# A change to a kernel

A Trainium2 kernel in raw Bass for eight cores. Each change is traced through the code before it is run; then its result is given, and at the end why.

## The inputs

From the reference program:

~~~python
kernel_name = 'mk_metaformer_d1_conv_nchw384_0df0a3'
~~~

The reference program's inputs, by name, type and shape, before any split over the cores:

~~~text
x: float32 [8, 384, 32, 32]
L0_conv_qkv_w: float32 [384, 1152]
L0_conv_qkv_b: float32 [1152]
L0_conv_proj_w: float32 [384, 384]
L0_conv_proj_b: float32 [384]
L0_conv_mlp_w1: float32 [2, 192]
L0_conv_mlp_b1: float32 [192]
L0_conv_mlp_w2: float32 [192, 8]
L0_conv_mlp_b2: float32 [8]
L0_ffn_W1: float32 [1536, 384]
L0_ffn_b1: float32 [1536]
L0_ffn_W2: float32 [384, 1536]
L0_ffn_b2: float32 [384]
~~~

## The kernel

This version passes the check below. Parts that the changes do not touch are left out, as marked.

~~~python
from contextlib import ExitStack
import concourse.bass as bass
from concourse import mybir
F32 = mybir.dt.float32
F16 = mybir.dt.float16
ALU = mybir.AluOpType
ACT = mybir.ActivationFunctionType
AX_X = mybir.AxisListType.X
P = 128
B, C, HT, WD = 8, 384, 32, 32
CORES = B
N = HT * WD
KC = C // P
HEADS = 8
D = C // HEADS
PAIRS = HEADS // 2
SEAT = P // 2
NT = N // P
RT = P // WD
HALF = N // 2
# ... lines 21 to 23 left out
FF = 4 * C
FK = FF // P
# ... lines 26 to 33 left out
PITCH = 2 * HT
PTS = 2 * HT * PITCH
ROW = (HT + NT * RT - RT - 1) * PITCH + WD
TCH = PTS // HALF
TDY = HALF // PITCH
# ... lines 39 to 43 left out
QH, QL, KH, KL = range(4)
FOLD = C // 2
BLOCK = 4
FOLD_TO = FOLD // 16
LOT = 6
LOTS = [[(0, r + n, c) for n in range(LOT)] for r in range(0, FK, LOT) for c in range(KC)]
LOTS += [[(1, r, c + n) for n in range(LOT // KC) for r in range(KC)] for c in range(0, FK, LOT // KC)]
SIGNS = (FK, FF // HALF * KC)
LOTS1 = sum(lot[0][0] == 0 for lot in LOTS)
LAST = UNITS - 1
def order(text):
    steps = []
    for word in text.split():
        kind = word.rstrip("0123456789.")
        steps.append((kind, *(int(n) for n in word[len(kind):].split(".") if n)))
# ... lines 59 to 84 left out
    norm1.1.1 norm1.1.2 rest1.1.1 fa5.0 rest1.1.2 fa6.0 fa7.0 fa8.0 fa9.0 fa10.0 fa11.0 fa0.1 fa1.1 fa2.1 fa3.1
    fa4.1 fa5.1 fa6.1 fa7.1 fa8.1 fa9.1 fa10.1 fa11.1""")
ACT_ORDER = order("""
    qk0.0 qk1.0 qk0.1 ct0 s0.1 e0.0 e0.2 qk1.1 e0.3 s0.4 e0.1 ct1 e0.5 e0.6 qk0.2 e0.4 e0.7 s1.1 e1.0 e1.2 e1.1
    qk1.2 s1.4 sums0 e1.3 e1.5 ct2 e1.4 qk0.3 e1.6 s2.1 e2.0 lift e1.7 e2.2 qk1.3 e2.3 s2.4 e2.1 ct3 e2.5 e2.4
    parts0 e2.6 e2.7 s3.1 sums1 e3.0 s3.4 e3.2 e3.1 sums2 e3.3 ct4 parts1 e3.5 e3.4 e3.7 e3.6 s4.1 e4.2 e4.0 s4.4
    sums3 e4.3 sign0.0 e4.1 sign0.1 sign0.2 sign0.3 sign0.4 sign0.5 e4.5 sign0.6 e4.4 ct5 sign0.7 e4.6 sign0.8 e4.7
    sign0.9 sign0.10 sign0.11 s5.1 e5.0 sums4 lot0 parts2 e5.2 lot1 e5.1 s5.4 lot2 e5.3 ct6 e5.5 lot3 lot4 e5.4
    parts3 e5.6 lot5 e5.7 s6.1 e6.0 e6.2 s6.4 e6.3 sums5 e6.1 sign1.0 sign1.1 e6.5 sign1.2 e6.4 sign1.3 ct7 parts4
    sign1.4 e6.6 sign1.5 sign1.6 sign1.7 sign1.8 split e6.7 s7.1 sums6 e7.2 e7.0 lot6 parts5 e7.1 s7.4 e7.3 parts6
    e7.5 e7.4 lot7 lot8 square1.0.0 e7.6 square1.0.1 square1.0.2 e7.7 lot9 sums7 lot10 lot11 var1.0 parts7 high1.0.0
    high1.0.1 high1.0.2 fa0.0 fa1.0 square1.1.0 square1.1.1 fa2.0 square1.1.2 fa3.0 fa4.0 var1.1 fa5.0 fa6.0 fa7.0
    high1.1.0 high1.1.1 high1.1.2 fa8.0 fa9.0 fa10.0 fa11.0 fa0.1 fa1.1 fa2.1 fa3.1 fa4.1 fa5.1 fa6.1 fa7.1 fa8.1
    fa9.1 fa10.1 fa11.1""")
POOL_ORDER = order("""
# ... lines 100 to 114 stand in the diff
    for step in FIRST + PE_ORDER + LATE:
        if step[0] not in WITH_TILE:
            continue
        small = step in (("ot", LAST), ("rb", LAST)) or step[0] in ("mean", "var", "rstd") and step[1:] == (1, 1)
        slot = RING + count[1] % 2 if small else count[0] % RING
        places[("qk", *step[1:]) if step[0] == "qkh" else step] = (slot, uses[slot])
        uses[slot] += 1
        count[small] += 1
    return places
PLACE = ring_places()
def metaformer(nc, x, qkv_w, qkv_b, proj_w, proj_b, mlp_w1, mlp_b1, mlp_w2, mlp_b2, W1, b1, W2, b2, live_in, out):
    x_v = x.rearrange("(k p) h w -> p k (h w)", p=P)
    out_v = out.rearrange("(k p) h w -> p k (h w)", p=P)
    tab = nc.dram_tensor("tab", (HEADS, PTS), F32, kind="Internal").ap()
    es = ExitStack()
    def sbuf(name, shape, dt=F32):
        return es.enter_context(nc.sbuf_tensor(name, shape, dt))
    def sem(name):
        return es.enter_context(nc.semaphore(name))
    with es:
        program(nc, sbuf, sem, es, x_v, out_v, tab, qkv_w, qkv_b, proj_w, proj_b, mlp_w1, mlp_b1, mlp_w2, mlp_b2,
                W1, b1, W2, b2, live_in)
def program(nc, sbuf, sem, es, x_v, out_v, tab, qkv_w, qkv_b, proj_w, proj_b, mlp_w1, mlp_b1, mlp_w2, mlp_b2,
            W1, b1, W2, b2, live_in):
    ident, mean_w = (sbuf(n, [P, P]) for n in ("ident", "mean_w"))
    idh = sbuf("idh", [P, P], F16)
    pick = sbuf("pick", [P, 2])
    eps = sbuf("eps", [P, 2])
    t = sbuf("t", [P, KC, N])
    xn = sbuf("xn", [P, 2, KC, N], F16)
    bias = sbuf("bias", [P, 2, 2, ROW])
    room = sbuf("room", [P, 7680])
    qk = sbuf("qk", [P, QBUF, 4, N], F16)
    v = sbuf("v", [P, NT, HEADS, SEAT])
    zp = sbuf("zp", [P, Z, 2, HALF])
    xo = sbuf("xo", [P, PAIRS, N])
    quot = sbuf("quot", [P, HALF])
    bv = quot[:, 0:C]
    std, rstd = (sbuf(n, [P, NT]) for n in ("std", "rstd"))
    cm = sbuf("cm", [P, 2, 2 * HT2])
    ct = sbuf("ct", [2 * HT2, 2, P], F16)
    rc, sums = (sbuf(n, [P, 2, HT2]) for n in ("rc", "sums"))
    qkb, qkb_in, qkb_cs = (sbuf(n, [P, 2 * PAIRS]) for n in ("qkb", "qkb_in", "qkb_cs"))
# ... lines 158 to 164 stand in the diff
    prod = [sbuf(f"prod{i}", [P, rows[i], GROUPS]) for i in range(2)]
    part = sbuf("part", [P, FK, FOLD_TO])
    rs, rm, live = ([sbuf(f"{n}{i}", [P, rows[i]]) for i in range(2)] for n in ("rs", "rm", "live"))
    gs, gm = ([sbuf(f"{n}{i}", [P, GROUPS]) for i in range(2)] for n in ("gs", "gm"))
    def f16(flat, cols):
        return flat.bitcast(F16).rearrange("p (k n) -> p k n", n=cols)
    QKC = 2 * HEADS * SEAT
    WC = QKC + C
    wh = f16(room[:, 0:KC * WC // 2], WC)
    wl = f16(room[:, KC * WC // 2:KC * WC], WC)
    wtmp = room[:, KC * WC:KC * (WC + 3 * C)].rearrange("p (k n) -> p k n", n=3 * C)
    raw_cols, cols = FK * C, (C, FF)
    raw = [room[:, 0:raw_cols].rearrange("p (k n) -> p k n", n=n) for n in cols]
    sg = [xn[:, :, :, :].rearrange("p s k n -> p (s k n)")[:, 0:raw_cols].rearrange("p (k n) -> p k n", n=n)
# ... lines 179 to 181 left out
    w2t = f16(room[:, PAIRS * C:PAIRS * C + FK * C // 2], C)
    made = bias[:, 1, :, :].rearrange("p h n -> p (h n)")
# ... lines 184 to 186 left out
    CH = 2 * HALF
# ... lines 188 to 191 left out
    tab_s = zp_flat[:, 4 * N:4 * N + 2 * HALF].rearrange("p (r n) -> p r n", r=2)
# ... lines 193 to 206 left out
    xs = [[zp_flat[:, KC * N + f * HALF:KC * N + (f + 1) * HALF] for f in range(2)],
          [room[:, PAIRS * C + FK * C // 2:raw_cols][:, 0:HALF]] * 2]
    fold = xn[:, :, :, :].rearrange("p s k n -> p (s k n)").bitcast(F32)[:, raw_cols // 2:raw_cols // 2 + BLOCK * FOLD]\
        .rearrange("p (k n) -> p k n", n=FOLD)
    y = bias[:, :, :, :].rearrange("p s h n -> p (s h n)")[:, 0:FK * N].rearrange("p (f k n) -> p k f n", f=2, n=HALF)
    y2 = xo
    NV = NT * HEADS * SEAT // HALF
    h = [(v_flat[:, n * HALF:(n + 1) * HALF] if n < NV else qk_flat[:, (n - NV) * HALF:(n - NV + 1) * HALF])
         .bitcast(F16).rearrange("p (s n) -> p s n", s=2) for n in range(2 * FK)]
    ring = [es.enter_context(nc.psum_tensor(f"ring{i}", [P, 2 * HALF], F32)) for i in range(RING)]
    acc = es.enter_context(nc.psum_tensor("acc", [P, 2, HALF], F32))
    tiles = [*ring, *(acc[:, f, :] for f in range(2))]
    ready = [sem(f"ready{i}") for i in range(len(tiles))]
    free = [sem(f"free{i}") for i in range(len(tiles))]
    names = ("iotas", "pads", "consts", "masks", "mlp_in", "mlp2_in", "wqkv_in", "qkb_in_s", "late_in", "flag_in",
             "coord", "hid_ready", "tab_ready", "tab_made", "tab_out", "lifted", "wh_ready", "wl_ready", "qkb_ready",
             "pool_added", "xc_ready", "sq_ready", "xs_ready", "sqs_ready", "rstd_ready", "folded", "xn_ready",
             "xh_ready", "xl_pool", "xl_dve", "qh_ready", "ones", "p_ready", "pv_done", "osb_ready", "sums_in",
             "rc_ready", "chain", "gsums", "signs", "idh_ready", "wp_pads", "wp_in", "wp_lifted", "wp_high", "wp_low",
# ... lines 226 to 232 stand in the diff
    pre_ready = [sem(f"pre_ready{i}") for i in range(2)]
    raw_in = [sem(f"raw_in{i}") for i in range(2)]
    bias_in = [sem(f"bias_in{p}") for p in range(PAIRS)]
    max_in = [sem(f"max_in{i}") for i in range(2)]
    def taken(eng, tile):
        slot, c = PLACE[tile]
        eng.wait_ge(free[slot], c + 1)
        if slot >= RING and c == 0:
            eng.wait_ge(S["osb_ready"], UNITS - 1 + slot - RING)
        return tiles[slot], ready[slot]
    def filled(eng, tile):
        slot, c = PLACE[tile]
        eng.wait_ge(ready[slot], c + 1)
        return tiles[slot], free[slot]
    def read(eng, tile):
        slot, c = PLACE[tile]
        eng.wait_ge(free[slot], c + 2)
    def backwards(a):
        return bass.AP(a.tensor, a.offset + a.shape[1] - 1, [list(a.ap[0]), [-1, a.shape[1]]])
    def half(f):
        return slice(f * HALF, (f + 1) * HALF)
    def unit(u):
        return u // 2, u % 2
    def seat(hh):
        return slice(hh * SEAT, (hh + 1) * SEAT)
    def rows_of(a, at, heads, lines):
        dims = [list(d) for d in a.ap]
        return bass.AP(a.tensor, a.offset + at, [*dims[:heads], [PITCH, lines], [1, WD]])
# ... lines 261 to 263 left out
    def score_bias(u, j):
        p, f = unit(u)
        return rows_of(bias[:, p % 2, :, :], (RT * j + (HT // 2) * (1 - f)) * PITCH, 2, HT // 2)
    def max_bias(u, hh, i):
        p, f = unit(u)
        return rows_of(bias[:, p % 2, hh, :], (HT - RT - RT * (HT2 * f + i)) * PITCH, 1, HT)
# ... lines 270 to 275 left out
    def remainder(eng, ops, ln, f, k, done):
        n = (2 * ln + f) * KC + k
        eng.wait_ge(S["xh_ready"], n + 1)
        ops.tensor_tensor(xn[:, 1, k, half(f)], xc[ln][:, k, half(f)], xn[:, 0, k, half(f)], ALU.subtract)\
            .then_inc(S[done], 1)
    FOLDS = FK // BLOCK * 5
# ... lines 282 to 295 left out
    def load_bias(eng, p, parts):
        for r in parts:
            src = bass.AP(tab.tensor, tab.offset + 2 * p * PTS + r * PITCH, [[1, WD], [PTS, 2], [1, ROW]])
            eng.dma_start(bias[r * WD:(r + 1) * WD, p % 2, :, :], src).then_inc(bias_in[p], 16)
    @block.sync
    def _(sp):
        def load_weights(i):
            if i < 2:
                if i == 1:
                    sp.wait_ge(S["signs"], FK)
                else:
                    for step in (("qk", 1, 3), ("v", NT // 2 - 1)):
                        read(sp, step)
                sp.wait_ge(max_in[1], 32 * (2 + i))
                sp.dma_start(raw[i], (W1, W2)[i].rearrange("(k p) n -> p k n", p=P)).then_inc(raw_in[i], 16)
                return
            sp.wait_ge(S["wp_pads"], 1)
            for hh in range(2):
                sp.dma_start(wp[SEAT * hh:SEAT * hh + D, :, :],
                             proj_w.rearrange("(p t d) n -> t d p n", t=2, d=D)[hh]).then_inc(S["wp_in"], 16)
        with nc.allow_non_contiguous_dma(reason="biases by partition"):
            for k in range(2):
                sp.dma_start(w1c[:, k, :], mlp_w1[k].rearrange("(a p) -> p a", a=2)).then_inc(S["mlp_in"], 16)
            sp.dma_start(b1c, mlp_b1.rearrange("(a p) -> p a", a=2)).then_inc(S["mlp_in"], 16)
            for k in range(KC):
                sp.dma_start(t[:, k, :], x_v[:, k, :]).then_inc(x_in[k], 16)
            sp.wait_ge(S["pads"], 2)
            sp.dma_start(w2p[:, :, 0:HEADS], mlp_w2.rearrange("(a p) n -> p a n", a=2)).then_inc(S["mlp2_in"], 16)
            for c in range(RT):
                sp.dma_start(b2c[c * 32:c * 32 + HEADS, :], mlp_b2.rearrange("(p a) -> p a", a=1))\
                    .then_inc(S["mlp2_in"], 16)
            sp.dma_start(wtmp, qkv_w.rearrange("(k p) n -> p k n", p=P)).then_inc(S["wqkv_in"], 16)
            sp.wait_ge(S["qkb_pads"], 1)
            for hh in range(2):
                at = qkv_b[hh * D:hh * D + 1]
                sp.dma_start(qkb_in[SEAT * hh:SEAT * hh + D, :],
                             bass.AP(at.tensor, at.offset, [[1, D], [2 * D, 2 * PAIRS]])).then_inc(S["qkb_in_s"], 16)
            sp.dma_start(bv, qkv_b[2 * C:3 * C].rearrange("(a n) -> a n", a=1).to_broadcast([P, C]))\
                .then_inc(S["bv_in"], 16)
            sp.wait_ge(S["tab_ready"], 2)
            for c in range(RT):
                sp.dma_start(tab.rearrange("h (r c n) -> c h r n", r=2, c=RT)[c], tab_s[c * 32:c * 32 + HEADS, :, :])\
                    .then_inc(S["tab_out"], 16)
            sp.wait_ge(S["tab_out"], 16 * RT)
            load_bias(sp, 0, range(RT // 2))
            load_bias(sp, 1, range(RT))
        with nc.allow_non_contiguous_dma(reason="biases by partition"):
            sp.dma_start(pb[:, :], proj_b.rearrange("(k p) -> p k", p=P)).then_inc(S["late_in"], 16)
            sp.dma_start(b1s[:, :], b1.rearrange("(k p) -> p k", p=P)).then_inc(S["late_in"], 16)
            sp.dma_start(b2s[:, :], b2.rearrange("(k p) -> p k", p=P)).then_inc(S["late_in"], 16)
            sp.dma_start(flag[:, :], live_in.to_broadcast([P, 1])).then_inc(S["flag_in"], 16)
        def next_bias(p):
            u = 2 * p - 3
            for j in range(NT):
                if (u, j) not in POOLED:
                    read(sp, ("s", u, j))
            sp.wait_ge(S["pool_added"], sum(at <= (u, NT - 1) for at in POOLED))
            load_bias(sp, p, range(RT))
        next_bias(2)
        load_weights(0)
# ... lines 356 to 366 stand in the diff
    def _(pool):
        nc.gpsimd.iota(steps_y[:, 0:PITCH], [[-1, PITCH]], base=HT - 1, channel_multiplier=0,
                       allow_small_or_imprecise_dtypes=True).then_inc(S["iotas"], 1)
        nc.gpsimd.memset(w2p, 0.0).then_inc(S["pads"], 1)
        nc.gpsimd.memset(b2c, 0.0).then_inc(S["pads"], 1)
        nc.gpsimd.memset(mean_w[:, :], 1.0 / C).then_inc(S["consts"], 1)
        nc.gpsimd.memset(eps[:, 0:1], 1e-6).then_inc(S["consts"], 1)
        nc.gpsimd.memset(eps[:, 1:2], 1e-5).then_inc(S["consts"], 1)
        nc.gpsimd.memset(qkb_in[:, :], 0.0).then_inc(S["qkb_pads"], 1)
        n = 0
        def shape(tile, base, pattern, step, fill=1.0, op=ALU.not_equal):
            nonlocal n
            if n:
                pool.wait_ge(S["masks"], n)
            nc.gpsimd.affine_select(out=tile, in_=tile, compare_op=op, fill=fill, base=base, pattern=pattern,
# ... lines 382 to 396 left out
        for s, (k, a) in enumerate(PARTS):
# ... lines 398 to 401 left out
            src, high, rest = weight_views(k, a)
            nc.gpsimd.tensor_tensor(rest, src, high, ALU.subtract).then_inc(S["wl_ready"], 1)
        pool.wait_ge(S["tab_made"], TCH)
        nc.gpsimd.memset(v[:, :, :, D:], 1.0).then_inc(S["ones"], 1)
        for i, g in enumerate((G1, G2)):
# ... lines 407 to 410 left out
        def fold_rows(i, block):
            nonlocal folds
            pool.wait_ge(raw_in[i], 16)
            at = slice(block * BLOCK, (block + 1) * BLOCK)
            src, n = raw[i].rearrange("p k (b n) -> p (k b) n", n=C)[:, at, :], FOLD
            while n >= FOLD_TO:
# ... lines 417 to 420 left out
                to = fold[:, :, 0:n] if n > FOLD_TO else part[:, at, :]
                nc.gpsimd.tensor_tensor(to, src[:, :, 0:n], src[:, :, n:2 * n], ALU.add).then_inc(S["folded"], 1)
                src, n, folds = fold, n // 2, folds + 1
        def clear_pads():
            for j in range(NT):
                if (3, j) not in POOLED:
                    read(pool, ("s", 3, j))
# ... lines 428 to 432 left out
            p, f = unit(u)
            pool.wait_ge(S["xo_high"], u + 1)
            nc.gpsimd.tensor_tensor(xo_parts[:, p, f, 1, :], quot[:, :], xo_parts[:, p, f, 0, :], ALU.subtract)\
                .then_inc(S["xo_low"], 1)
        def add_bias(u, j):
            read(pool, ("s", u, j))
            pool.wait_ge(bias_in[u // 2], 16 * RT)
            scores = lines(probs(u, j))
            nc.gpsimd.tensor_tensor(scores, scores, score_bias(u, j), ALU.add).then_inc(S["pool_added"], 1)
        def rest(ln, f, k):
            remainder(pool, nc.gpsimd, ln, f, k, "xl_pool")
        does = {"pads": clear_pads, "split": split_rest, "parts": quotients_rest, "s": add_bias, "fold": fold_rows,
                "rest": rest}
        for kind, *at in POOL_ORDER:
# ... lines 447 to 453 stand in the diff
    def _(pe):
        def table_chunk(c):
            pe.wait_ge(S["hid_ready"], c + 1)
            g = 32 * (c % RT)
            for a in range(2):
                last = nc.tensor.matmul(acc[g:g + 32, c // RT, :], w2p[:, a, :], hid[c][:, a, :], start=a == 0,
                                        stop=a == 1)
            last.then_inc(S["tab_made"], 1)
        def means(ln, f):
            buf, done = taken(pe, ("mean", ln, f))
            pe.wait_ge(S["xs_ready"], (2 * ln + f + 1) * (KC - 1))
            nc.tensor.matmul(buf[:, 0:HALF], mean_w[:, :], xs[ln][f], start=True, stop=True).then_inc(done, 1)
        def variances(ln, f):
            buf, done = taken(pe, ("var", ln, f))
            pe.wait_ge(S["sqs_ready"], (2 * ln + f + 1) * (KC - 1))
            for i in range(HT2):
                at = f * HALF + i * P
                last = nc.tensor.matmul(buf[:, i:i + 1], sq[ln][:, 0, at:at + P], mean_w[:, 0:1], start=True, stop=True)
            last.then_inc(done, 1)
        def spread_rstd(ln, f):
            buf, done = taken(pe, ("rstd", ln, f))
            pe.wait_ge(S["rstd_ready"], 2 * ln + f + 1)
            for i in range(HT2):
                c = f * HT2 + i
                last = nc.tensor.matmul(buf[:, i * P:(i + 1) * P], rstd[:, c:c + 1].to_broadcast([P, P]), ident[:, :],
                                        start=True, stop=True)
            last.then_inc(done, 1)
# ... lines 481 to 484 left out
        def project_qk(s, p, f):
            buf, done = taken(pe, ("qk", s, p)) if f == 0 else (tiles[PLACE["qk", s, p][0]], ready[PLACE["qk", s, p][0]])
            at = (s * PAIRS + p) * P
            for n, (w, x_s, k) in enumerate(terms):
# ... lines 489 to 494 left out
                last = nc.tensor.matmul(buf[:, half(f)], w[:, k, at:at + P], xn[:, x_s, k, half(f)],
                                        start=n == 0, stop=n == len(terms) - 1)
            if f == 1:
                last.then_inc(done, 1)
# ... lines 499 to 502 left out
        def project_v(n2):
            buf, done = taken(pe, ("v", n2))
# ... lines 505 to 508 left out
            for e in range(2):
                at = (2 * n2 + e) * P
                for n, (w, s, k) in enumerate(terms):
                    last = nc.tensor.matmul(buf[:, e * HALF:e * HALF + C], xn[:, s, k, at:at + P], w[:, k, QKC:WC],
                                            start=n == 0, stop=n == len(terms) - 1)
            last.then_inc(done, 1)
        def max_scores(u, n):
# ... lines 516 to 519 left out
            buf, done = taken(pe, ("m", u, n))
            at = N - (f * HT2 + i + 1) * P
            for e in range(2):
                last = nc.tensor.matmul(buf[:, half(e)], qk[seat(hh), p, QH, at:at + P], qk[seat(hh), p, KH, half(e)],
                                        start=True, stop=True)
            last.then_inc(done, 1)
        def turn_maxima(u):
            buf, done = taken(pe, ("ct", u))
            read(pe, ("m", u, NT - 1))
            nc.tensor.transpose(buf[0:2 * HT2, 0:P], cm[:, u % 2, :], ident[:, :]).then_inc(done, 1)
        def scores(u, j):
            p, f = unit(u)
            buf, done = taken(pe, ("s", u, j))
            if j == 0:
                for side in range(2):
                    read(pe, ("qk", side, p))
                pe.wait_ge(max_in[u % 2], 32 * (u // 2 + 1))
            for n, (keys, queries) in enumerate(((KH, QH), (KH, QL), (KL, QH))):
                for hh in range(2):
                    last = nc.tensor.matmul(buf[:, half(hh)], qk[seat(hh), p, keys, j * P:(j + 1) * P],
                                            qk[seat(hh), p, queries, half(1 - f)], start=n == 0, stop=n == 2)
            last.then_inc(done, 1)
        def values(u, j):
# ... lines 543 to 545 left out
            if first:
                if u == 0:
                    pe.wait_ge(S["ones"], 1)
                    pe.wait_ge(S["tab_ready"], 2)
                    read(pe, ("v", NT // 2 - 1))
                if u >= 2:
                    pe.wait_ge(S["osb_ready"], u - 1)
            for hh in range(2):
                last = nc.tensor.matmul(acc[SEAT * hh:SEAT * (hh + 1), f, :], v[:, j, 2 * p + hh, :],
                                        zp[:, (u * NT + j) % Z, hh, :], start=first, stop=last_one)
            last.then_inc(S["pv_done"], 1)
        def turn_sums(u):
            p, f = unit(u)
            buf, done = taken(pe, ("ot", u))
            pe.wait_ge(S["osb_ready"], u + 1)
            for i in range(HT2):
                last = nc.tensor.matmul(buf[:, 2 * i:2 * i + 2], xo[:, p, f * HALF + i:(f + 1) * HALF:HT2], pick[:, :],
                                        start=True, stop=True)
            last.then_inc(done, 1)
        def spread_sums(u):
            buf, done = taken(pe, ("rb", u))
            read(pe, ("ot", u)) if u == LAST else pe.wait_ge(S["rc_ready"], u + 1)
            for i in range(HT2):
                for hh in range(2):
                    last = nc.tensor.matmul(buf[SEAT * hh:SEAT * (hh + 1), i:HALF:HT2],
                                            rc[:, hh, i:i + 1].to_broadcast([P, SEAT]), ident[:, :],
                                            start=True, stop=True)
            last.then_inc(done, 1)
        def group_sums(i):
            buf, done = taken(pe, ("gsum", i))
            pe.wait_ge(S["gsums"], i + 1)
            nc.tensor.matmul(buf[:, 0:GROUPS], mean_w[:, :], gs[i][:, :], start=True, stop=True).then_inc(done, 1)
        def turn_lot(q):
            buf, done = taken(pe, ("lot", q))
# ... lines 580 to 584 left out
            for n, (_, r, c) in enumerate(LOTS[q]):
                last = nc.tensor.transpose(dst[:, n * P:(n + 1) * P], sg[i][:, r, c * P:(c + 1) * P], idh[:, :])
            last.then_inc(done, 1)
        def project_out(step, m, f, pairs):
            buf, done = taken(pe, (step, m, f))
# ... lines 590 to 592 left out
            for p in pairs:
                for n, (w, part) in enumerate(((wph, 0), (wpl, 0), (wph, 1))):
                    last = nc.tensor.matmul(buf[:, 0:HALF], w[:, p, m * P:(m + 1) * P], xo_parts[:, p, f, part, :],
                                            start=p == pairs[0] and n == 0, stop=p == pairs[-1] and n == 2)
            last.then_inc(done, 1)
# ... lines 598 to 601 left out
        def first_layer(o, f):
            buf, done = taken(pe, ("fa", o, f))
            if o == f == 0:
                read(pe, ("lot", LOTS1 - 1))
            for s in range(2):
                for k in range(KC):
                    if o == s == 0:
                        pe.wait_ge(S["xh_ready"], (2 + f) * KC + k + 1)
                    elif o == k == 0:
                        normalised(1, f)
                    last = nc.tensor.matmul(buf[:, 0:HALF], w1t[:, k, o * P:(o + 1) * P], xn[:, s, k, half(f)],
                                            start=s == 0 and k == 0, stop=s == 1 and k == KC - 1)
            last.then_inc(done, 1)
        def spread_max(s):
            buf, done = taken(pe, ("gam", s))
# ... lines 617 to 630 stand in the diff
        def keep_clock(n):
            for _ in range(n):
                nc.tensor.matmul(acc[:, 0, 0:P], mean_w[:, :], mean_w[:, :], start=True, stop=True)
        pe.wait_ge(S["consts"], 3)
        pe.wait_ge(S["mlp2_in"], 16 * (RT + 1))
        for c in range(TCH):
            table_chunk(c)
        for f in range(2):
            means(0, f)
        for f in range(2):
            variances(0, f)
        pe.wait_ge(S["masks"], 4)
        for f in range(2):
            spread_rstd(0, f)
        does = {"qkh": project_first, "qk": project_second, "v": project_v, "m": max_scores, "ct": turn_maxima, "s": scores, "pv": values,
                "ot": turn_sums, "rb": spread_sums, "gsum": group_sums, "lot": turn_lot, "pa": project_most,
                "pb": project_last, "fa": first_layer, "mean": means, "var": variances, "rstd": spread_rstd}
        for kind, *at in PE_ORDER:
            does[kind](*at)
# ... lines 650 to 658 stand in the diff
        def square(ln, f, k):
            if k < KC - 1:
                act.wait_ge(S["xc_ready"], (2 * ln + f) * (KC - 1) + k + 1)
            else:
                read(act, ("mean", ln, f))
            nc.scalar.activation(sq[ln][:, k, half(f)], xc[ln][:, k, half(f)], ACT.Square).then_inc(S["sq_ready"], 1)
        def deviation(ln, f):
            buf, done = filled(act, ("var", ln, f))
            nc.scalar.activation(std[:, f * HT2:(f + 1) * HT2], buf[:, 0:HT2], ACT.Sqrt, bias=eps[:, ln:ln + 1])\
                .then_inc(done, 1)
        def high_part(ln, f, k):
            if ln == 1 and k == 0:
                filled(act, ("lot", len(LOTS) - 1))
            if k < KC - 1:
                act.wait_ge(S["xn_ready"], (2 * ln + f) * (KC - 1) + k + 1)
            else:
                read(act, ("rstd", ln, f))
            nc.scalar.activation(xn[:, 0, k, half(f)], xc[ln][:, k, half(f)], ACT.Copy).then_inc(S["xh_ready"], 1)
        def qk_high(s, p):
            buf, _ = filled(act, ("qk", s, p))
# ... lines 679 to 681 left out
            nc.scalar.activation(qk[:, p, KH if s else QH, :], buf[:, :] if s else backwards(buf[:, :]),
                                 ACT.Identity, bias=qkb[:, c:c + 1]).then_inc(S["qh_ready"], 1)
        def maxima_out(u):
            buf, done = filled(act, ("ct", u))
# ... lines 686 to 689 left out
            read(act, ("ct", u))
            for hh in range(2):
                act.dma_start(qk[SEAT * hh + D:SEAT * hh + D + 1, p, QH, half(1 - f)],
                              ct[hh * HT2:(hh + 1) * HT2, u % 2, :]).then_inc(max_in[u % 2], 16)
        def scores_out(u, j):
            buf, done = filled(act, ("s", u, j))
            probs_free(act, u, j)
            nc.scalar.activation(probs(u, j), buf[:, :].rearrange("p (h n) -> p h n", h=2), ACT.Copy).then_inc(done, 1)
        def exponentials(u, j):
            if (u, j) in POOLED:
                act.wait_ge(S["pool_added"], POOLED.index((u, j)) + 1)
            else:
                read(act, ("s", u, j))
            nc.scalar.activation(probs(u, j), probs(u, j), ACT.Exp, scale=SCALE).then_inc(S["p_ready"], 1)
        def products_out(u):
            p, f = unit(u)
            act.wait_ge(S["pv_done"], (u + 1) * NT)
            nc.scalar.activation(backwards(xo[:, p, half(f)]), acc[:, f, :], ACT.Copy).then_inc(S["osb_ready"], 1)
            if u < LAST:
# ... lines 709 to 711 left out
                for hh in range(2):
                    row = xo[SEAT * hh + D:SEAT * hh + D + 1, p, half(f)]
                    act.dma_start(sums[:, hh, :], row.rearrange("o (t i) -> o t i", i=HT2)).then_inc(S["sums_in"], 16)
        def quotients_high(u):
            p, f = unit(u)
            read(act, ("rb", u))
            nc.scalar.activation(xo_parts[:, p, f, 0, :], quot[:, :], ACT.Copy).then_inc(S["xo_high"], 1)
        def lift_image():
            act.wait_ge(S["late_in"], 48)
            for m in range(KC):
                nc.scalar.activation(t[:, m, :], t[:, m, :], ACT.Identity, bias=pb[:, m:m + 1])\
# ... lines 723 to 727 left out
        def take_signs(i, n):
            act.wait_ge(S["chain"], 5 * (i + 1))
            if i == 1 and n == 0:
                filled(act, ("lot", LOTS1 - 1))
            r, part = divmod(n, SIGNS[i] // rows[i])
            at = slice(None) if i == 0 else half(part)
            nc.scalar.activation(sg[i][:, r, at], raw[i][:, r, at], ACT.Sign, bias=rm[i][:, r:r + 1],
                                 scale=live[i][:, r:r + 1]).then_inc(S["signs"], 1)
        def lot_out(q):
            buf, done = filled(act, ("lot", q))
            i, r, c = LOTS[q][0]
            dst = w1t[:, c, r * P:(r + LOT) * P] if i == 0 else \
                w2t[:, c:c + LOT // KC, :].rearrange("p c n -> p (c n)")
            nc.scalar.activation(dst, buf[:, :].bitcast(F16)[:, 0:LOT * P], ACT.Copy).then_inc(done, 1)
        def first_out(o, f):
            buf, done = filled(act, ("fa", o, f))
            if o == 0:
                for j in range(NT):
                    if (5 + 2 * f, j) not in POOLED:
                        read(act, ("s", 5 + 2 * f, j))
# ... lines 748 to 759 stand in the diff
            for k, a in parts:
                src, high, _ = weight_views(k, a)
                nc.scalar.activation(high, src, ACT.Copy, scale=WS).then_inc(S["wh_ready"], 1)
        for c in range(TCH):
            act.wait_ge(pre_ready[c % 2], c // 2 + 1)
            nc.scalar.activation(hid[c], pre[c].rearrange("p a y x -> p a (y x)"), ACT.Gelu).then_inc(S["hid_ready"], 1)
        for f in range(2):
            for k in range(KC):
                square(0, f, k)
        act.wait_ge(S["tab_out"], 16 * RT)
        load_bias(act, 0, range(RT // 2, RT))
        act.wait_ge(S["wqkv_in"], 16)
        high_weights(PARTS[0:KC])
        for f in range(2):
            deviation(0, f)
        for f in range(2):
            for k in range(KC):
                high_part(0, f, k)
        high_weights(PARTS[KC:])
        act.wait_ge(S["masks"], 2)
        nc.scalar.activation(idh[:, :], ident[:, :], ACT.Copy).then_inc(S["idh_ready"], 1)
        does = {"qk": qk_high, "ct": maxima_out, "s": scores_out, "e": exponentials, "sums": products_out,
                "sign": take_signs, "lot": lot_out, "fa": first_out, "square": square, "var": deviation,
                "high": high_part, "parts": quotients_high, "lift": lift_image, "split": split_weights}
        for kind, *at in ACT_ORDER:
            does[kind](*at)
        act.wait_ge(S["s_ready0"], 1)
        for f in range(2):
# ... lines 788 to 800 stand in the diff
            for k in range(KC):
                dve.wait_ge(x_in[k], 16) if ln == 0 else read(dve, ("pb", k, f))
                if k > 0:
                    n = (2 * ln + f) * (KC - 1) + k
                    if k > 1:
                        dve.wait_ge(S["xs_ready"], n - 1)
                    nc.vector.tensor_tensor(xs[ln][f], t[:, 0, half(f)] if k == 1 else xs[ln][f], t[:, k, half(f)],
                                            ALU.add).then_inc(S["xs_ready"], 1)
        def centred(ln, f, k):
            buf, done = filled(dve, ("mean", ln, f))
            nc.vector.tensor_tensor(xc[ln][:, k, half(f)], t[:, k, half(f)], buf[:, 0:HALF], ALU.subtract)\
                .then_inc(S["xc_ready"] if k < KC - 1 else done, 1)
        def square_sum(ln, f):
            for k in range(1, KC):
                n = (2 * ln + f) * (KC - 1) + k
# ... lines 816 to 818 left out
                nc.vector.tensor_tensor(sq[ln][:, 0, half(f)], sq[ln][:, 0, half(f)], sq[ln][:, k, half(f)], ALU.add)\
                    .then_inc(S["sqs_ready"], 1)
        def inverse(ln, f):
            read(dve, ("var", ln, f))
            at = slice(f * HT2, (f + 1) * HT2)
            nc.vector.reciprocal(rstd[:, at], std[:, at]).then_inc(S["rstd_ready"], 1)
        def normalise(ln, f, k):
            buf, done = filled(dve, ("rstd", ln, f))
            nc.vector.tensor_tensor(xc[ln][:, k, half(f)], xc[ln][:, k, half(f)], buf[:, 0:HALF], ALU.mult)\
# ... lines 828 to 830 left out
        def qk_rest(s, p):
            buf, done = filled(dve, ("qk", s, p))
# ... lines 833 to 838 left out
        def v_out(n2):
            buf, done = filled(dve, ("v", n2))
            if n2 == 0:
                dve.wait_ge(S["bv_in"], 16)
            for e in range(2):
                last = nc.vector.scalar_tensor_tensor(out=v[:, 2 * n2 + e, :, 0:D],
                                                      in0=buf[:, e * HALF:e * HALF + C].rearrange("p (h d) -> p h d", d=D),
                                                      scalar=1.0 / WS, in1=bv.rearrange("p (h d) -> p h d", d=D),
                                                      op0=ALU.mult, op1=ALU.add)
            last.then_inc(done, 1)
        def row_max(u, n):
# ... lines 850 to 853 left out
            buf, done = filled(dve, ("m", u, n))
# ... lines 855 to 858 left out
        def add_bias(u, j):
            buf, done = filled(dve, ("s", u, j))
# ... lines 861 to 863 left out
        def divide(u):
            p, f = unit(u)
            buf, done = filled(dve, ("rb", u))
            if u:
                dve.wait_ge(S["xo_low"], u)
            nc.vector.tensor_tensor(quot[:, :], xo[:, p, half(f)], buf[:, 0:HALF], ALU.mult).then_inc(done, 1)
        def inverse_sums(u):
# ... lines 871 to 874 left out
            buf, done = filled(dve, ("ot", u))
# ... lines 876 to 893 left out
        def group_means(i):
            g, shape = (G1, G2)[i], [P, rows[i], GROUPS]
            buf, done = filled(dve, ("gsum", i))
            nc.vector.tensor_scalar(gm[i][:, :], buf[:, 0:GROUPS], -float(C) / (g * cols[i]), None, ALU.mult)\
                .then_inc(done, 1)
            read(dve, ("gsum", i))
# ... lines 900 to 902 left out
        def residual(step, m, f):
            buf, done = filled(dve, (step, m, f))
            if step == "pa" and m == 0:
                dve.wait_ge(S["t_ready"], KC)
            if step == "pb":
                read(dve, ("pa", m, f))
            nc.vector.scalar_tensor_tensor(out=t[:, m, half(f)], in0=buf[:, 0:HALF], scalar=1.0 / WS,
                                           in1=t[:, m, half(f)], op0=ALU.mult, op1=ALU.add).then_inc(done, 1)
        def residual_most(m, f):
            residual("pa", m, f)
        def residual_last(m, f):
            residual("pb", m, f)
        def largest(src, s, n):
            nc.vector.tensor_reduce(out=am[:, s, n:n + 1], in_=src, axis=AX_X, op=ALU.max, apply_absolute_value=True)\
                .then_inc(S[f"max{s}"], 1)
        def scale_of(s, n):
            dve.wait_ge(S[f"max{s}"], n)
            nc.vector.tensor_reduce(out=am1[:, s:s + 1], in_=am[:, s, 0:n], axis=AX_X, op=ALU.max)\
                .then_inc(S[f"am{s}"], 1)
            buf, done = filled(dve, ("gam", s))
            nc.vector.tensor_reduce(out=gam[:, s:s + 1], in_=buf[:, 0:P], axis=AX_X, op=ALU.max).then_inc(done, 1)
            read(dve, ("gam", s))
            nc.vector.tensor_scalar(ge[:, s:s + 1], gam[:, s:s + 1], QEPS, 1.0 / QB, ALU.add, ALU.mult)\
                .then_inc(S[f"link{s}"], 1)
# ... lines 927 to 932 stand in the diff
            n = f * FK + k
            dve.wait_ge(S["g_ready"], n + 1)
            nc.vector.tensor_scalar(h[n][:, 0, :], y[:, k, f, :], CLIP, None, ALU.min).then_inc(S["hh_ready"], 1)
            dve.wait_ge(S["hh_ready"], n + 1)
            nc.vector.scalar_tensor_tensor(out=h[n][:, 1, :], in0=y[:, k, f, :], scalar=CLIP,
                                           in1=h[n][:, 0, :], op0=ALU.min, op1=ALU.subtract)\
                .then_inc(S["hl_ready"], 1)
        for w in (wh, wl):
            nc.vector.memset(w[:, :, 0:QKC].rearrange("p k (b d) -> p k b d", d=SEAT)[:, :, :, D:], 0.0)\
                .then_inc(S["coord"], 1)
        dve.wait_ge(S["iotas"], 1)
        nc.vector.tensor_scalar(steps_y[:, PITCH:], steps_y[:, 0:PITCH], 1.0 / (HT - 1), None, ALU.mult)\
            .then_inc(S["coord"], 1)
        dve.wait_ge(S["coord"], 3)
# ... lines 947 to 952 left out
        def lift(columns, parts):
            dve.wait_ge(S["wh_ready"], parts)
# ... lines 955 to 971 left out
        lift(slice(0, 2 * C), KC)
# ... lines 973 to 977 left out
        dve.wait_ge(S["qkb_ready"], 1)
        nc.vector.tensor_tensor(qkb[:, :], qkb_in[:, :], qkb_cs[:, :], ALU.add).then_inc(S["qkb_ready"], 1)
        for f in range(2):
            for k in range(KC):
                normalise(0, f, k)
            for k in range(1, KC):
                rest(0, f, k)
        lift(slice(2 * C, 3 * C), 2 * KC)
        def lift_weights():
            dve.wait_ge(S["wp_in"], 32)
            nc.vector.tensor_scalar(wp, wp, WS, None, ALU.mult).then_inc(S["wp_lifted"], 1)
        does = {"split": lift_weights, "qk": qk_rest, "v": v_out, "m": row_max, "s": add_bias, "ot": inverse_sums,
                "rb": divide, "gsum": group_means, "pa": residual_most, "pb": residual_last, "centre": centred,
                "norm": normalise, "rest": rest, "xs": channel_sum, "sq": square_sum, "rsum": row_sums,
# ... lines 992 to 1009 stand in the diff
            m, f = OUTS[n]
            tile = y2[:, m, half(f)]
            if step == "above":
                nc.vector.tensor_scalar(tile, tile, sc[:, 1:2], hi[:, 0:1], ALU.mult, ALU.min).then_inc(S["clipped"], 1)
            elif step == "below":
                dve.wait_ge(S["clipped"], OWN_OUTS.index(n) + 1)
                nc.vector.scalar_tensor_tensor(out=t[:, m, half(f)], in0=tile, scalar=lo[:, 0:1], in1=t[:, m, half(f)],
                                               op0=ALU.max, op1=ALU.add).then_inc(S["out_ready"], 1)
            else:
                dve.wait_ge(S["scaled"], SHARED_OUTS.index(n) + 1)
                nc.vector.tensor_scalar(tile, tile, hi[:, 0:1], lo[:, 0:1], ALU.min, ALU.max)\
                    .then_inc(S["shared_clipped"], 1)
_SHAPES = {"x": (C, HT, WD), "L0_conv_qkv_w": (C, 3 * C), "L0_conv_qkv_b": (3 * C,), "L0_conv_proj_w": (C, C),
           "L0_conv_proj_b": (C,), "L0_conv_mlp_w1": (2, MLP), "L0_conv_mlp_b1": (MLP,),
# ... lines 1024 to 1040 left out
~~~

## The check

Each version is built for the chip and then run in the instruction-level simulator with its race detector on. The run must end, and the outputs must be finite and agree with the reference within bounds. A version can fail by a data race, a semaphore race, a deadlock, NaN or inf, wrong values, a read of memory that it has not written, or a refusal by the build. The simulator fills memory that was never written with NaN and refuses most reads of bytes that still belong to an earlier tile. The race detector takes semaphore waits and drains, with what follows from them, as order. Queue order serves between TensorE's matmuls and transposes, except in the row-tile case below; on another engine it does not order a compute instruction's write after an earlier compute instruction's read, whatever the distance. It also counts as data races, when nothing orders them, two engines on one PSUM bank and 32-partition quadrant, reads included; two matmuls from different row tiles of one tiling mode into one bank and quadrant; and two Pool instructions in which different Q7 cores both read or both write the same 16 partitions, the cores being counted from each operand's start partition. A wait on an engine's compute instruction covers its earlier compute instructions. Most reads of SBUF or PSUM bytes last written under another tensor's name are refused, padding included.

## Change 1, to the kernel above

~~~diff
--- before.py
+++ after.py
@@ -100,15 +100,17 @@
     s0.1 s0.4 s1.1 s1.4 s2.1 s2.4 s3.1 parts0 s3.4 fold0.0 fold0.1 fold0.2 s4.1 s4.4 parts1 s5.1 parts2 pads s5.4
     fold1.0 fold1.1 fold1.2 s6.1 parts3 s6.4 parts4 split s7.1 parts5 parts6 s7.4 parts7 rest1.0.0 rest1.1.0""")
 FIRST = [("mean", 0, 0), ("mean", 0, 1), ("var", 0, 0), ("var", 0, 1), ("rstd", 0, 0), ("rstd", 0, 1)]
-LATE = [("gam", 0)] + [("fb", m, f) for f in range(2) for m in range(KC)] + [("gam", 1)]
+LATE = [("gam", 0)] + [("fb", m) for m in range(KC)] + [("gam", 1)]
 POOLED = [tuple(at) for kind, *at in POOL_ORDER if kind == "s"]
 E_AT = {tuple(at): n for n, at in enumerate(at for kind, *at in ACT_ORDER if kind == "e")}
 PV_AT = {tuple(at): n for n, at in enumerate(at for kind, *at in PE_ORDER if kind == "pv")}
 OUTS = [(m, f) for f in range(2) for m in range(KC)]
 SHARED_OUTS = (2, 4)
 OWN_OUTS = (0, 1, 3, 5)
-FINISH = (("above", 0), ("above", 1), ("below", 0), ("both", 2), ("below", 1), ("above", 3), ("both", 4), ("below", 3),
-          ("above", 5), ("below", 5))
+FINISH = (("above", 0), ("above", 1), ("both", 2), ("above", 3), ("both", 4), ("above", 5), ("below", 0), ("below", 1),
+          ("below", 3), ("below", 5))
+PIECES = [(m, f, slice(f * HALF, (f + 1) * HALF)) for m, f in OUTS[:-1]]
+PIECES += [(KC - 1, 1, slice(HALF + n * HALF // 2, HALF + (n + 1) * HALF // 2)) for n in range(2)]
 WITH_TILE = ("qkh", "v", "m", "ct", "s", "rb", "gsum", "lot", "pa", "pb", "mean", "var", "rstd", "ot", "fa", "fb", "gam")
 def ring_places():
     places, uses, count = {}, [0] * (RING + 2), [0, 0]
@@ -158,7 +160,7 @@
     pb = sbuf("pb", [P, KC])
     b1s, b2s = sbuf("b1s", [P, FK]), sbuf("b2s", [P, KC])
     flag, hi, lo = (sbuf(n, [P, 1]) for n in ("flag", "hi", "lo"))
-    am = sbuf("am", [P, 2, 2 * FK])
+    am = sbuf("am", [P, 2, 2 * FK + 1])
     am1, gam, ge, sc = (sbuf(n, [P, 2]) for n in ("am1", "gam", "ge", "sc"))
     rows = (FK, KC)
     mask = [sbuf(f"mask{i}", [P, rows[i], GROUPS]) for i in range(2)]
@@ -226,7 +228,7 @@
              "t_ready", "xo_high", "xo_low", "qkb_pads", "bv_in",
              "max0", "max1", "am0", "am1", "link0", "link1",
              "s_ready0", "s_ready1", "bound", "g_ready", "hh_ready", "hl_ready", "clipped", "out_ready", "scaled",
-             "shared_clipped", "shared_out",
+             "shared_clipped", "shared_out", "y_part", "fb_done", "y2_ready",
              "out_done")
     S = {n: sem("s_" + n) for n in names}
     x_in = [sem(f"x_in{k}") for k in range(KC)]
@@ -356,11 +358,9 @@
         next_bias(3)
         load_weights(1)
         load_weights(2)
-        for n, (m, f) in enumerate(OUTS):
-            if n in SHARED_OUTS:
-                sp.wait_ge(S["shared_out"], SHARED_OUTS.index(n) + 1)
-            else:
-                sp.wait_ge(S["out_ready"], OWN_OUTS.index(n) + 1)
+        for i, n in enumerate(OWN_OUTS):
+            m, f = OUTS[n]
+            sp.wait_ge(S["out_ready"], i + 1)
             sp.dma_start(out_v[:, m, half(f)], t[:, m, half(f)]).then_inc(S["out_done"], 16)
         sp.wait_ge(S["out_done"], 16 * 2 * KC)
     @block.gpsimd
@@ -447,7 +447,7 @@
             does[kind](*at)
         for i, n in enumerate(SHARED_OUTS):
             m, f = OUTS[n]
-            pool.wait_ge(S["shared_clipped"], i + 1)
+            pool.wait_ge(S["shared_clipped"], len(SHARED_OUTS))
             nc.gpsimd.tensor_tensor(t[:, m, half(f)], t[:, m, half(f)], y2[:, m, half(f)], ALU.add)\
                 .then_inc(S["shared_out"], 1)
     @block.tensor
@@ -617,14 +617,20 @@
             pe.wait_ge(S[f"am{s}"], 1)
             nc.tensor.matmul(buf[:, 0:P], am1[:, s:s + 1].to_broadcast([P, P]), ident[:, :], start=True, stop=True)\
                 .then_inc(done, 1)
-        def second_layer(f, ms):
-            bufs = [taken(pe, ("fb", m, f)) for m in ms]
+        def second_layer(pieces):
+            bufs = []
+            for m, f, at in pieces:
+                if f == 0:
+                    buf, done = taken(pe, ("fb", m))
+                else:
+                    buf, done = tiles[PLACE["fb", m][0]], S["fb_done"]
+                bufs.append((m, f, at, buf, done))
             for k in range(FK):
-                n = f * FK + k
                 for s in range(2):
-                    pe.wait_ge(S[("hh_ready", "hl_ready")[s]], n + 1)
-                    for m, (buf, done) in zip(ms, bufs):
-                        last = nc.tensor.matmul(buf[:, 0:HALF], w2t[:, k, m * P:(m + 1) * P], h[n][:, s, :],
+                    pe.wait_ge(S[("hh_ready", "hl_ready")[s]], pieces[0][1] * FK + k + 1)
+                    for m, f, at, buf, done in bufs:
+                        src = h[f * FK + k][:, s, at.start - f * HALF:at.stop - f * HALF]
+                        last = nc.tensor.matmul(buf[:, at], w2t[:, k, m * P:(m + 1) * P], src,
                                                 start=k == 0 and s == 0, stop=k == FK - 1 and s == 1)
                         if k == FK - 1 and s == 1:
                             last.then_inc(done, 1)
@@ -650,9 +656,10 @@
         keep_clock(KEEP)
         spread_max(0)
         keep_clock(KEEP)
-        second_layer(0, range(KC))
-        second_layer(1, range(KC - 1))
-        second_layer(1, range(KC - 1, KC))
+        second_layer(PIECES[0:KC])
+        second_layer(PIECES[KC:2 * KC - 1])
+        for piece in PIECES[2 * KC - 1:]:
+            second_layer([piece])
         spread_max(1)
     @block.scalar
     def _(act):
@@ -748,12 +755,19 @@
                 act.wait_ge(S["pool_added"], sum(at <= (5 + 2 * f, NT - 1) for at in POOLED))
             if o == f == 0:
                 act.wait_ge(S["late_in"], 48)
-            nc.scalar.activation(y[:, o, f, :], buf[:, 0:HALF], ACT.Identity, bias=b1s[:, o:o + 1])\
-                .then_inc(done, 1)
-        def second_out(m, f):
-            buf, done = filled(act, ("fb", m, f))
-            nc.scalar.activation(y2[:, m, half(f)], buf[:, 0:HALF], ACT.Identity, bias=b2s[:, m:m + 1])\
-                .then_inc(done, 1)
+            parts = 2 if (o, f) == (FK - 1, 1) else 1
+            for n in range(parts):
+                at = slice(n * HALF // parts, (n + 1) * HALF // parts)
+                nc.scalar.activation(y[:, o, f, at], buf[:, at], ACT.Identity, bias=b1s[:, o:o + 1])\
+                    .then_inc(done if n == parts - 1 else S["y_part"], 1)
+        def second_out(n):
+            m, f, at = PIECES[n]
+            if f == 0:
+                buf, done = filled(act, ("fb", m))
+            else:
+                buf, done = tiles[PLACE["fb", m][0]], S["y2_ready"]
+                act.wait_ge(S["fb_done"], n - KC + 1)
+            nc.scalar.activation(y2[:, m, at], buf[:, at], ACT.Identity, bias=b2s[:, m:m + 1]).then_inc(done, 1)
         for s in free:
             act.sem_inc(s, 1)
         def high_weights(parts):
@@ -788,13 +802,16 @@
             for k in range(FK):
                 nc.scalar.activation(y[:, k, f, :], y[:, k, f, :], ACT.Gelu, scale=sc[:, 0:1])\
                     .then_inc(S["g_ready"], 1)
-        for f in range(2):
-            for m in range(KC):
-                second_out(m, f)
+        for n in range(len(PIECES)):
+            second_out(n)
         act.wait_ge(S["s_ready1"], 1)
         for n in SHARED_OUTS:
             m, f = OUTS[n]
             nc.scalar.activation(y2[:, m, half(f)], y2[:, m, half(f)], ACT.Copy, scale=sc[:, 1:2]).then_inc(S["scaled"], 1)
+        for i, n in enumerate(SHARED_OUTS):
+            m, f = OUTS[n]
+            act.wait_ge(S["shared_out"], i + 1)
+            act.dma_start(out_v[:, m, half(f)], t[:, m, half(f)]).then_inc(S["out_done"], 16)
     @block.vector
     def _(dve):
         def channel_sum(ln, f):
@@ -927,6 +944,12 @@
             dve.wait_ge(S[f"link{s}"], 1)
             nc.vector.reciprocal(sc[:, s:s + 1], ge[:, s:s + 1]).then_inc(S[f"s_ready{s}"], 1)
         def first_max(o, f):
+            if (o, f) == (FK - 1, 1):
+                dve.wait_ge(S["y_part"], 1)
+                largest(y[:, o, f, 0:HALF // 2], 0, f * FK + o)
+                read(dve, ("fa", o, f))
+                largest(y[:, o, f, HALF // 2:], 0, f * FK + o + 1)
+                return
             read(dve, ("fa", o, f))
             largest(y[:, o, f, :], 0, f * FK + o)
         def hidden(k, f):
@@ -992,18 +1015,20 @@
                 "rstd": inverse, "fa": first_max}
         for kind, *at in DVE_ORDER:
             does[kind](*at)
-        scale_of(0, 2 * FK)
+        scale_of(0, 2 * FK + 1)
         dve.wait_ge(S["flag_in"], 16)
         nc.vector.tensor_scalar(hi[:, :], flag[:, :], CLIP, None, ALU.mult).then_inc(S["bound"], 1)
         nc.vector.tensor_scalar(lo[:, :], flag[:, :], -CLIP, None, ALU.mult).then_inc(S["bound"], 1)
         for f in range(2):
             for k in range(FK):
                 hidden(k, f)
-        for f in range(2):
-            for m in range(KC):
-                read(dve, ("fb", m, f))
-                largest(y2[:, m, half(f)], 1, f * KC + m)
-        scale_of(1, 2 * KC)
+        for n, (m, f, at) in enumerate(PIECES):
+            if f == 0:
+                read(dve, ("fb", m))
+            else:
+                dve.wait_ge(S["y2_ready"], n - KC + 1)
+            largest(y2[:, m, at], 1, n)
+        scale_of(1, len(PIECES))
         dve.wait_ge(S["s_ready1"], 1)
         dve.wait_ge(S["bound"], 2)
         for step, n in FINISH:
~~~

### Trace

1. The hunks, in order.
 - `LATE` has three `("fb", m)` tiles instead of six; `FINISH` is reordered; `PIECES` is new.
 - `am` goes from 24 to 25 columns per side.
 - New semaphores: `y_part`, `fb_done`, `y2_ready`.
 - SP stores only `OWN_OUTS`; ACT stores `SHARED_OUTS` after `shared_out`.
 - Pool waits for `shared_clipped` at 2 before either addition.
 - `second_layer` takes pieces; the PE calls become groups [0:3], [3:5], [5], [6].
 - `first_out` splits (11, 1) into two ACT instructions; `second_out` goes by piece.
 - `first_max` splits (11, 1); `scale_of` takes 25, and then 7.

2. `PIECES` by hand. `HALF` is 512. `OUTS[:-1]` gives (0,0), (1,0), (2,0) at 0:512, then (0,1), (1,1) at 512:1024. The two appended pieces are (2,1) at 512+0:512+256 = 512:768, and 768:1024. There are seven pieces, n = 0..6. [0:3] is f=0, [3:5] is m=0,1 of f=1, and [5:] is one piece per call.

3. Ring slots. Is a later tile put into a slot still in use? Each ring tile is [P, 1024] fp32, 4 KiB or two banks; `acc` takes two more of the eight, so at most three ring tiles fit. With three, `gam0` takes some slot a, `fb0` a+1, `fb1` a+2, `fb2` a again, and `gam1` a+1. `taken` for `fb2` waits until the DVE has freed `gam0`, which `scale_of(0, ...)` does before the hidden loop; no cycle arises. `gam1` re-enters `fb0`'s slot after the f=0 increment of `free`, although f=1 uses the same tile later. `spread_max(1)` also waits `am1` at 1, which follows all seven maxima, each behind its ACT read. That place is ordered.

4. Counting the new semaphores. `fb_done` receives one from each of pieces 3, 4, 5, 6, in PE order, so values 1..4. ACT waits `n - KC + 1`: 1 for n=3, 3 for n=5, 4 for n=6. `y2_ready` runs the same way, and DVE waits 1..4. For f=0, `filled` waits on `ready`, and the ACT instruction increments `free` once, so `read(dve, ("fb", m))` at c+2 matches. These counts agree.

5. The split first layer. For (11,1), ACT writes `y` columns 0:256 with `y_part`, then 256:512 with `done`. DVE waits `y_part` 1, reads the first half into column 1*12+11 = 23, then reads `free` and puts the second into column 24. `max0` reaches 24+1 = 25, which is what `scale_of(0, 25)` awaits; `am` has 25 columns. Both ACT instructions read the same PSUM bank, on one engine after the PE finished that tile, and the slot is freed by the second. No conflict there.

6. The finish. "above" runs 0, 1, 3, 5, so `clipped` gives 1..4, as `OWN_OUTS.index(n) + 1` expects. "both" 2 and 4 wait `scaled` 1 and 2, which ACT gives after `s_ready1`. "below" order 0, 1, 3, 5 matches `out_ready` as SP waits for it. Pool's wait at 2 covers both clips. Could ACT store `t` too early? It waits `shared_out` i+1, and Pool raises that per tile. Four SP and two ACT stores give 16*6 = 96, equal to `16 * 2 * KC`. This holds.

7. Bank use in the f=0/f=1 sharing. While ACT reads columns 0:512 of an `fb` tile, the PE writes columns 512:1024. A bank is 2 KiB, 512 fp32, so with the 4 KiB tiles these are banks 0 and 1 of the slot. Is there a collision? No: the banks differ, and the Trainium skill's PSUM page makes the conflict one of bank and quadrant.

8. Now pieces 5 and 6. Both lie in `tiles[PLACE["fb", 2][0]]`, at columns 512:768 and 768:1024, bytes 2048..3071 and 3072..4095 of the tile. Both sit inside the second 2 KiB bank, on all 128 partitions.
 After its last matmul, piece 5 does `last.then_inc(done, 1)`, making `fb_done` 3. ACT's `second_out(5)` then passes `act.wait_ge(S["fb_done"], n - KC + 1)` with 3 and reads `buf[:, 512:768]`.
 The PE goes on to `second_layer([piece])` for piece 6. Does it wait for that read? In the `f == 0` test it takes the else branch: `tiles[PLACE["fb", m][0]], S["fb_done"]`, with no `taken` and hence no `free` wait. Its only waits are `hh_ready`/`hl_ready` at `1*12 + k + 1` = 13..24. Piece 5 already waited for the same values, and DVE's `hidden` raises them, never ACT's read of `fb`. So 24 matmuls of 256 columns write the upper half of the bank with nothing ordering them after ACT's read of the lower half.

9. Could another line close it? In the removed form, the last f=1 tile was a single tile with one `ready`, so ACT began only after the PE had finished with that bank. Now ACT is released by piece 5 precisely so that it overlaps piece 6. The waits on `y2_ready` are DVE's only; `am1` gates only `spread_max(1)`, after piece 6. Disjoint columns do not help: the PSUM page states that a TensorE write against a ScalarE read collides within one bank and quadrant even at disjoint columns.
 Piece 6's `start` would clear the bank's written bits, but piece 5 is already complete, so its data survive; that adds no separate fault in values.

10. Weighing. Slots, counts, `am` width and the finish order all hold. The one unclosed place is ACT reading columns 512:768 of `fb2` while the PE writes 768:1024 of the same bank, on every partition. It does not hinge on timing for the detector, since no wait orders the pair in either schedule. The forecast is a data race of the PSUM bank kind.

Verdict before the run: it fails with a data race (chance of passing: 4 in 100).

### Result

The version failed with a data race.

~~~text
PsumBankConflict: PSUM bank conflict (core 0): Activation READ(ring1) and the earlier PE WRITE(ring1) both use PSUM bank 3, partitions 0-31, and nothing orders them: the earlier instruction is PE instruction #1451 and engine Activation is only synchronized with PE instructions through #1431.
Prior Instruction I-2294 :  PE Matmult wait:S[s_hl_ready]>=22 out=[dt.float32@ring1_set+768:[[1024, 128], [1, 256]]] in=[dt.float16@qk_set+14080:[[16384, 128], [1, 256]], dt.float16@room_set+6784:[[15360, 128], [1, 128]]] start_tensor_calc=False stop_tensor_calc=False tile_size=(128, 128) tile_position=(0, 0) 
Current Instruction I-2869 : ACT Activation wait:S[s_fb_done]>=3 out=[dt.float32@xo_set+2560:[[4096, 128], [1, 256]]] in=[dt.float32@ring1_set+512:[[1024, 128], [1, 256]], dt.float32@b2s_set+2:[[3, 128], [1, 1]], 1, 0] func=ActivationFunctionType.Identity  update:S[s_y2_ready]++1
~~~

## Trying a fix

Step 8 found it: ACT I-2869, released by `s_fb_done` at 3, reads `ring1` from 512; PE #1451, piece 6, writes from 768, also bank 3. Piece 6 needs another bank. The tile's first bank serves once ACT has read the f=0 piece, so piece 5's read still overlaps.

~~~diff
--- before.py
+++ after.py
@@ -112,4 +112,6 @@
 PIECES = [(m, f, slice(f * HALF, (f + 1) * HALF)) for m, f in OUTS[:-1]]
 PIECES += [(KC - 1, 1, slice(HALF + n * HALF // 2, HALF + (n + 1) * HALF // 2)) for n in range(2)]
+def psum_cols(at):
+    return slice(0, HALF // 2) if at.start == N - HALF // 2 else at
 WITH_TILE = ("qkh", "v", "m", "ct", "s", "rb", "gsum", "lot", "pa", "pb", "mean", "var", "rstd", "ot", "fa", "fb", "gam")
 def ring_places():
@@ -625,4 +627,6 @@
                 else:
                     buf, done = tiles[PLACE["fb", m][0]], S["fb_done"]
+                    if psum_cols(at).start != at.start:
+                        read(pe, ("fb", m))
                 bufs.append((m, f, at, buf, done))
             for k in range(FK):
@@ -631,5 +635,5 @@
                     for m, f, at, buf, done in bufs:
                         src = h[f * FK + k][:, s, at.start - f * HALF:at.stop - f * HALF]
-                        last = nc.tensor.matmul(buf[:, at], w2t[:, k, m * P:(m + 1) * P], src,
+                        last = nc.tensor.matmul(buf[:, psum_cols(at)], w2t[:, k, m * P:(m + 1) * P], src,
                                                 start=k == 0 and s == 0, stop=k == FK - 1 and s == 1)
                         if k == FK - 1 and s == 1:
@@ -768,5 +772,5 @@
                 buf, done = tiles[PLACE["fb", m][0]], S["y2_ready"]
                 act.wait_ge(S["fb_done"], n - KC + 1)
-            nc.scalar.activation(y2[:, m, at], buf[:, at], ACT.Identity, bias=b2s[:, m:m + 1]).then_inc(done, 1)
+            nc.scalar.activation(y2[:, m, at], buf[:, psum_cols(at)], ACT.Identity, bias=b2s[:, m:m + 1]).then_inc(done, 1)
         for s in free:
             act.sem_inc(s, 1)
~~~

Piece 6 now writes bank 2 of `ring1` while ACT reads piece 5 from bank 3. The new `read` waits for `free` at c + 2, which `second_out(2)` alone supplies; that instruction depends on nothing from piece 6, so no cycle arises. Columns of `y2` and `h` stay the same, and no semaphore total changes. The remaining risk is a second fault hidden behind the first, such as one in the reordered finish or its stores, whose printed waits appear complete. Chance of passing: 90 in 100.

The patched version passed the check.

The pass confirms that ACT's read of piece 5 and the matmuls of piece 6 no longer meet in one bank, and that no further fault is reported. The patched version was not run on a chip. It cures the fault by moving piece 6 to the tile's first bank; the added `read` orders the reuse of that bank, and no more order than that is added. Piece 6 must await `second_out(2)`; the split and the permitted overlap stay.

## Why change 1 failed

The deciding rule is the check's: two engines on one PSUM bank and 32-partition quadrant race unless something orders them, reads included. The Trainium skill's PSUM page agrees, even for disjoint columns. Before the change, each `fb` tile had its own `taken`, and `ready` rose only after its last matmul.

A chip would be harmed if the two overlapped (not run): that page measures wrong data for colliding readers and a run ending with status 1004.

The trace in hindsight. The forecast was right. Step 8 decided it, by finding "no `free` wait", and step 9 closed the disjoint-columns objection. Recounted: seven pieces, `max0` 24 + 1 = 25, `out_done` 16 * 6 = 96, and piece 6's waits 13 to 24 all hold. Step 3's "With three" rests on the `RING` value in left-out lines; the banks bound it at three, and the message's `ring1` in bank 3 fits 4 KiB tiles. The patched version's pass leaves the doubts of steps 3 to 6 without a reported fault in the simulator, since it keeps those lines apart from where piece 6 lies and its added wait.

To carry over. When a matmul output is split into pieces so that another engine can read one while the PE writes the next, check that the pieces lie in different PSUM banks (or quadrants) or that a wait orders the write after the read; disjoint columns of one bank do not suffice.
